# A change to a kernel

A Trainium2 kernel in raw Bass. Each change is traced through the code before it is run; then its result is given, and at the end why.

## The inputs

The reference program's inputs, by name, type and shape:

~~~text
L0_attn_x: float32 [8, 512, 256]
L0_attn_Wq: float32 [256, 256]
L0_attn_bq: float32 [256]
L0_attn_Wk: float32 [256, 256]
L0_attn_bk: float32 [256]
L0_attn_Wv: float32 [256, 256]
L0_attn_bv: float32 [256]
L0_attn_Wo: float32 [256, 256]
L0_attn_bo: float32 [256]
L0_ffn_w_gate: int32 [768, 256]
L0_ffn_w_up: int32 [768, 256]
L0_ffn_w_down: int32 [256, 768]
L1_attn_Wq: float32 [1024, 256]
L1_attn_Wk: float32 [1024, 256]
L1_attn_Wv: float32 [1024, 256]
L1_attn_Wo: float32 [256, 1024]
L1_ffn_W_r: float32 [256, 256]
L1_ffn_W_k: float32 [256, 256]
L1_ffn_W_v: float32 [256, 256]
L1_ffn_mu_r: float32 [256]
L1_ffn_mu_k: float32 [256]
~~~

## The kernel

This version passes the check below. Parts that the changes do not touch are left out, as marked.

~~~python
import numpy as np
import concourse.bass as bass
from concourse import mybir
from contextlib import ExitStack
F32 = mybir.dt.float32
F32R = mybir.dt.float32r
I32 = mybir.dt.int32
BF16 = mybir.dt.bfloat16
ALU = mybir.AluOpType
ACT = mybir.ActivationFunctionType
BATCH, T, D = 8, 512, 256
P = 128
NT = T // P
NC = D // P
EPS = 1e-5
BANK = 512
H0, HD0 = 16, 16
ROW0 = 64
KMAX = 3 * HD0
HID = 768
# ... lines 21 to 28 left out
UNITS = 5
MASKED = -1.0e30
class Signal:
    def __init__(self, sem, per, before=0):
        self.sem, self.per, self.before = sem, per, before
    def at(self, i, n):
        return i * self.per + n + self.before
class Ring:
    def __init__(self, banks, full, free, before=0):
        self.banks, self.full, self.free = banks, full, free
        full.before, free.before = before, before + len(banks)
    def bank(self, n):
        return self.banks[n % len(self.banks)]
    def claim(self, i, n):
        return self.free.at(i, n - len(self.banks) + 1)
    def arrived(self, i, n):
        return self.full.at(i, n + 1)
# ... lines 46 to 64 left out
def program(nc, a):
    x_mid = nc.dram_tensor("x_mid", (BATCH, T, D), F32, kind="Internal").ap()
    tok = lambda ap, i: ap[i].rearrange("(t p) d -> p t d", p=P)
    with ExitStack() as ctx:
        psum = ctx.enter_context(nc.psum_tensor("psum", [P, 8, BANK], F32))
        banks = [psum[:, b, :] for b in range(8)]
        ident = ctx.enter_context(nc.sbuf_tensor("ident", [P, P], F32))
        expo = ctx.enter_context(nc.sbuf_tensor("expo", [P, NT], F32))
        with ExitStack() as memory:
            tail = phase1(nc, ctx, memory, a, x_mid, tok, banks, ident, expo)
        with ExitStack() as memory:
            phase2(nc, ctx, memory, a, x_mid, tok, banks, ident, expo, tail)
class Weights:
    def __init__(self, nc, sem, plan, staging):
        self.nc, self.plan, self.staging, self.slots = nc, plan, staging, len(staging)
        self.loaded = [sem(f"w_loaded{n}") for n in range(self.slots)]
        self.high_done, self.low_done = sem("w_hi"), sem("w_lo")
# ... lines 82 to 85 left out
    def load(self, sp, n):
        if n >= self.slots:
            sp.wait_ge(self.low_done, n - self.slots + 1)
        sp.dma_start(self.raw(n), self.plan[n][0]).then_inc(self.loaded[n % self.slots], 16)
    def high(self, act, n):
        act.wait_ge(self.loaded[n % self.slots], 16 * (n // self.slots + 1))
        self.nc.scalar.activation(self.plan[n][1], self.raw(n), ACT.Copy).then_inc(self.high_done, 1)
    def low(self, dve, n):
        dve.wait_ge(self.high_done, n + 1)
        self.nc.vector.tensor_tensor(self.plan[n][2], self.raw(n), self.plan[n][1].bitcast(F32),
                                     ALU.subtract).then_inc(self.low_done, 1)
class Norm:
# ... lines 98 to 108 left out
    def statistics(self, dve, i, n, src, eps):
# ... lines 110 to 117 left out
        nc.vector.tensor_scalar(self.veps[:], self.mv[:, :, 1], eps, None,
                                ALU.add).then_inc(self.var_ready.sem, 1)
    def gpsimd(self, pool, i, n):
        pool.wait_ge(self.var_ready.sem, self.var_ready.at(i, n + 1))
        self.nc.gpsimd.tensor_tensor(self.rstd[:], self.veps[:], self.expo[:],
                                     ALU.pow).then_inc(self.rstd_ready.sem, 1)
# ... lines 124 to 126 left out
def product(nc, out, terms, chunks):
    todo = [(l, r, c) for c in range(chunks) for l, r in terms]
    for k, (l, r, c) in enumerate(todo):
        last = nc.tensor.matmul(out, l(c), r(c), start=(k == 0), stop=(k == len(todo) - 1))
    return last
def token_major(nc, out, x, w, t, cols, chunks):
    return product(nc, out, [(lambda c, p=p: p[:, c, t * P:(t + 1) * P], lambda c, q=q: q[:, c, cols])
                             for p, q in split_terms(*x, *w)], chunks)
# ... lines 135 to 137 left out
def phase1(nc, ctx, memory, a, x_mid, tok, banks, ident, expo):
    def sb(name, shape, dt=F32):
        return memory.enter_context(nc.sbuf_tensor("l0_" + name, shape, dt))
    def sbr(name, shape, dt=F32):
        return memory.enter_context(nc.sbuf_tensor("l0_" + name, shape, dt, side="right"))
    def sem(name):
        return ctx.enter_context(nc.semaphore("l0_" + name))
    def sig(name, per):
        return Signal(sem(name), per)
    wqkv = [sb("wqkv" + s, [P, NC, 3 * D], F32R) for s in ("_hi", "_lo")]
# ... lines 148 to 150 left out
    b_qkv = sb("b_qkv", [P, 3 * D])
# ... lines 152 to 157 left out
    xin = sb("xin", [P, NT, D])
# ... lines 159 to 162 left out
    v0 = sb("v0", [P, NT, H0, 32])
    rowmax = sb("rowmax", [P, NT, H0])
    maxT = sb("maxT", [4, 2, T], F32R)
    outT = sb("outT", [P, T])
    rden = sb("rden", [P, NT, 4])
    att = sbr("att", [P, NT, D])
    yT = [sbr("yT" + s, [P, NC, T], F32R) for s in ("_hi", "_lo")]
    xn = sbr("xn", [P, NT, D])
    x1 = sbr("x1", [P, NT, D])
# ... lines 172 to 174 left out
    dve_holder = sb("dve_holder", [P, len(banks)])
    act_holder = sb("act_holder", [P, len(banks)])
    norm_x = Norm(nc, sb, sig, expo, "x", 1)
    norm_f = Norm(nc, sbr, sig, expo, "f", 3)
    with nc.sbuf_tensor("l0_staging", [P, 2 * NM, T], F32, side="right") as raw:
        pass
    hT = [sbr("hT" + s, [P, NM, T], F32R) for s in ("_hi", "_lo")]
    slots = 2 * NM * T // HID
    staging = [raw[:].rearrange("p a b -> p (a b)")[:, s * HID:(s + 1) * HID] for s in range(slots)]
    with nc.sbuf_tensor("l0_probs", [P, PSLOTS, UNITS, BANK], F32) as probs:
        pass
    qkb = sb("qkb", [P, NT, 2 * D])
    rot = sb("rot", [P, 2, 2 * D])
# ... lines 188 to 199 stand in the diff
        fill[2 * m + 4] += [("hidden", m)]
        fill[min(2 * m + 5, H0 - 1)] += [("hidden_parts", m)]
    heads = []
    for step in range(4):
        for j in range(4):
            scores = [("score", 2 * (step - 1) + j - 2, u) for u in range(UNITS)] if j >= 2 and step >= 1 else []
            heads += [("max", 4 * step + j)]
            heads += scores[0:3]
            heads += [("maxT", step - 1)] if j == 0 and step >= 1 else []
            heads += fill[4 * step + j]
            heads += [("pv", step - 2)] if j == 1 and step >= 2 else []
            heads += [("outT", step - 2)] if j == 3 and step >= 2 else []
            heads += scores[3:5]
    last = [[("score", p, u) for u in range(UNITS)] for p in (6, 7)]
    heads += [("maxT", 3), ("x_stats",), ("pv", 2), ("down", 0), ("x_norm",)]
    heads += last[0][0:3] + [("down", 1), ("outT", 2)] + last[0][3:5] + last[1][0:3] + [("down", 2)] + last[1][3:5]
# ... lines 216 to 223 stand in the diff
    attention = {name for name, *_ in order} - ffn - first - loading
    def run(pieces, stages):
        for name, *k in order:
            for names, i in stages:
                if name in names and name in pieces:
                    pieces[name](i, *k)
    def program(eng, pieces):
        run(pieces, [(first, 0)])
        run(pieces, [(first, 1), (attention, 0), (loading, 0)])
        with eng.Fori(1, BATCH - 1) as i:
            run(pieces, [(first, i + 1), (attention, i), (ffn, i - 1)])
        run(pieces, [(attention, BATCH - 1), (ffn, BATCH - 2)])
        tail_pieces[eng.engine] = pieces
    tail_pieces = {}
    d_names, s_names, e_names = [], [], []
# ... lines 239 to 260 stand in the diff
    assert all(len(u) % len(r.banks) == 0 for u, r in ((du, ring_d), (su, ring_s), (eu, ring_e)))
    x_loaded = sig("x_loaded", 16)
# ... lines 263 to 273 stand in the diff
    stack_hi = sig("stack_hi", 2 * NT)
    stack_ready = sig("stack_ready", 2 * NT)
    first_max = sig("first_max", H0)
    max_placed = sig("max_placed", 64 * 4)
    masked = sig("masked", 3 * PAIRS)
    rden_ready = sig("rden_ready", 4)
# ... lines 280 to 286 left out
    plan = []
    for c in range(NC):
        plan.append((a["wqkv"][c * P:(c + 1) * P, :], wqkv[0][:, c, :], wqkv[1][:, c, :], False))
    for c in range(NC):
        plan.append((a["wo"][c * P:(c + 1) * P, :], wo[0][:, c, :], wo[1][:, c, :], False))
    for c in range(NC):
        for g in range(2):
            cols = slice(g * HID, (g + 1) * HID)
            plan.append((a["wgu"][c * P:(c + 1) * P, cols], wgu[0][:, c, cols], wgu[1][:, c, cols], True))
    for m in range(NM):
        plan.append((a["wd"][m * P:(m + 1) * P, :], wd[0][:, m, :], wd[1][:, m, :], True))
    weights = Weights(nc, sem, plan, staging)
    block = memory.enter_context(nc.Block())
    @block.sync
    def _(sp):
        sp.dma_start(xin[:], tok(a["x"], 0)).then_inc(x_loaded.sem, 16)
        for n in range(len(plan)):
            weights.load(sp, n)
        def maxima(i):
            for g in range(4):
                sp.wait_ge(ring_s.free.sem, ring_s.free.at(i, su["maxT", g] + 1))
                for j in range(4):
                    row = ROW0 * (j % 2) + KMAX
# ... lines 310 to 316 stand in the diff
            sp.dma_start(tok(x_mid, i), x1[:]).then_inc(x_stored.sem, 16)
        def residual(i, first=False):
            if not first:
                sp.wait_ge(x_stored.sem, x_stored.at(i, 0))
            sp.dma_start(x1[:], tok(a["x"], i)).then_inc(res_loaded.sem, 16)
        next_x(0)
        maxima(0)
        residual(0, first=True)
        with sp.Fori(1, BATCH - 1) as i:
# ... lines 326 to 332 left out
        tail_pieces[sp.engine] = {"store": lambda: store(BATCH - 1),
                                  "stored": lambda: sp.wait_ge(x_stored.sem, x_stored.at(BATCH, 0))}
    @block.gpsimd
    def _(pool):
        nc.gpsimd.memset(ident[:], 0.0).then_inc(consts, 1)
# ... lines 338 to 340 left out
        nc.gpsimd.memset(v0[:], 1.0).then_inc(consts, 1)
        nc.gpsimd.memset(stackq[:].bitcast(F32), 0.0).then_inc(consts, 1)
        nc.gpsimd.memset(stackk[:].bitcast(F32), 0.0).then_inc(consts, 1)
        pool.wait_ge(consts, 7)
        for eye in (ident, identb):
            nc.gpsimd.affine_select(out=eye[:], in_=eye[:], compare_op=ALU.not_equal, fill=1.0, base=0,
                                    pattern=[[-1, P]], channel_multiplier=1).then_inc(consts, 1)
        nc.gpsimd.affine_select(out=causal[:], in_=causal[:], compare_op=ALU.is_ge, fill=MASKED, base=0,
                                pattern=[[-1, P]], channel_multiplier=1).then_inc(consts, 1)
# ... lines 350 to 357 stand in the diff
            r = rot[:, t % 2, :].rearrange("p (h e r) -> p h e r", e=2, r=HD0 // 2)
            for e in range(2):
                s = sin[:, t, 8 * e:8 * e + 8].unsqueeze(1).broadcast_to([P, 2 * H0, 8])
                nc.gpsimd.tensor_tensor(r[:, :, e, :], x[:, :, 1 - e, :], s, ALU.mult).then_inc(rot_ready.sem, 1)
        def parts(i, t):
            pool.wait_ge(stack_hi.sem, stack_hi.at(i, 2 * t + 2))
            for k, (stack, lo) in enumerate(((stackq, 1), (stackk, 2))):
                st = stack[:, t % 2, :].rearrange("p (h r) -> p h r", r=ROW0)
                full = rop[:, t, k * D:(k + 1) * D].rearrange("p (h r) -> p h r", r=HD0)
                nc.gpsimd.tensor_tensor(st[:, :, lo * HD0:(lo + 1) * HD0], full,
                                        st[:, :, 0:HD0].bitcast(F32), ALU.subtract).then_inc(stack_ready.sem, 1)
        def score(i, p, u):
            if u == UNITS - 1:
                pool.wait_ge(ring_s.free.sem, ring_s.free.at(i, su["score", p, u] + 1))
                hold(nc, pool_holder[:, p:p + 1], expo)
                mask_pair(pool, nc, probs[:, p % PSLOTS, :, :], masked)
        def hidden(i, m):
            pool.wait_ge(hid_hi.sem, hid_hi.at(i, m + 1))
            nc.gpsimd.tensor_tensor(hT[1][:, m, :], hid[:, m % 2, :], hT[0][:, m, :].bitcast(F32),
                                    ALU.subtract).then_inc(hid_split.sem, 1)
        def x2(i):
            pool.wait_ge(normed.sem, normed.at(i, NT + NT // 2))
# ... lines 380 to 386 stand in the diff
    @block.scalar
    def _(act):
        act.dma_start(b_qkv[:], a["b_qkv"].partition_broadcast(P)).then_inc(c_loaded, 16)
        act.dma_start(b_o[:], a["b_o"].partition_broadcast(P)).then_inc(c_loaded, 16)
        act.dma_start(cos[:], a["cos"].rearrange("(t p) r -> p t r", p=P)).then_inc(c_loaded, 16)
        act.dma_start(sin[:], a["sin"].rearrange("(t p) r -> p t r", p=P)).then_inc(c_loaded, 16)
        for n in range(NC):
            weights.high(act, n)
        act.wait_ge(consts, 11)
# ... lines 396 to 406 stand in the diff
                act.wait_ge(ring_s.full.sem, ring_s.arrived(i, su["stack", t - 2, "k", 1]))
            for k, (stack, step) in enumerate(((stackq, 2), (stackk, 1))):
                st = stack[:, t % 2, :].rearrange("p (h s r) -> p h s r", s=ROW0 // HD0, r=HD0)
                full = rop[:, t, k * D:(k + 1) * D].rearrange("p (h r) -> p h r", r=HD0)
                nc.scalar.activation(st[:, :, 0:step + 1:step, :],
                                     full.unsqueeze(2).broadcast_to([P, H0, 2, HD0]),
                                     ACT.Copy).then_inc(stack_hi.sem, 1)
        def stack(i, t):
            for k, dst in (("q", qT), ("k", kT)):
                for half in range(2):
                    n = su["stack", t, k, half]
                    act.wait_ge(ring_s.full.sem, ring_s.arrived(i, n))
                    nc.scalar.activation(dst[:, 4 * half:4 * half + 4, t * P:(t + 1) * P],
                                         ring_s.bank(n).rearrange("p (a b) -> p a b", b=P),
                                         ACT.Copy).then_inc(ring_s.free.sem, 1)
        def row_max(i, g):
            n = su["maxT", g]
            act.wait_ge(ring_s.full.sem, ring_s.arrived(i, n))
            nc.scalar.activation(maxT[:, g % 2, :], ring_s.bank(n)[0:4, :], ACT.Copy,
                                 scale=-1.0).then_inc(ring_s.free.sem, 1)
        def score(i, p, u):
            if u == 0 and p >= PSLOTS:
                act.wait_ge(ring_d.full.sem, ring_d.arrived(i, du["pv", (p - PSLOTS) // 2]))
            n = su["score", p, u]
            act.wait_ge(ring_s.full.sem, ring_s.arrived(i, n))
            nc.scalar.activation(probs[:, p % PSLOTS, u, :], ring_s.bank(n), ACT.Exp,
                                 scale=HD0 ** -0.5).then_inc(ring_s.free.sem, 1)
        def y_T(name):
            def high(i, c):
                n = eu[name, c]
                act.wait_ge(ring_e.full.sem, ring_e.arrived(i, n))
                nc.scalar.activation(yT[0][:, c, :], ring_e.bank(n), ACT.Copy).then_inc(yT_hi.sem, 1)
            return high
        def hidden_high(i, m):
            act.wait_ge(ring_e.free.sem, ring_e.free.at(i, eu["up", m] + 1))
            nc.scalar.activation(hT[0][:, m, :], hid[:, m % 2, :], ACT.Copy).then_inc(hid_hi.sem, 1)
        def gate(i, m):
            n = eu["gate", m]
            act.wait_ge(ring_e.full.sem, ring_e.arrived(i, n))
            if m >= 2:
# ... lines 447 to 453 stand in the diff
        for n in range(NC):
            weights.low(dve, n)
        dve.wait_ge(c_loaded, 64)
        dve.wait_ge(consts, 11)
        for b in range(len(ring_d.banks)):
            nc.vector.memset(dve_holder[:, b:b + 1], 0.0).then_inc(ring_d.free.sem, 1)
        for b in range(len(ring_d.banks), len(ring_d.banks) + len(ring_e.banks)):
            nc.vector.memset(dve_holder[:, b:b + 1], 0.0).then_inc(ring_e.free.sem, 1)
        def x_stats(i):
            dve.wait_ge(x_loaded.sem, x_loaded.at(i, 16))
            norm_x.statistics(dve, i, 0, lambda t: xin[:, t, :], EPS)
        def x_norm(i):
# ... lines 466 to 491 stand in the diff
            nc.vector.tensor_tensor(rop[:, t, :], rop[:, t, :], rot[:, t % 2, :], ALU.add).then_inc(rop_ready.sem, 1)
        def row_max(i, h):
            for b, tiles in enumerate(max_tiles):
                n = du["max", h, b]
                dve.wait_ge(ring_d.full.sem, ring_d.arrived(i, n))
                for t, c0 in tiles:
                    nc.vector.tensor_reduce(rowmax[:, t, h:h + 1], ring_d.bank(n)[:, c0:c0 + (t + 1) * P],
                                            mybir.AxisListType.X, ALU.max).then_inc((ring_d.free if t else first_max).sem, 1)
        def pv(i, g):
            n = du["pv", g]
            dve.wait_ge(ring_d.full.sem, ring_d.arrived(i, n))
            nc.vector.tensor_copy(outT[:], ring_d.bank(n)).then_inc(ring_d.free.sem, 1)
        def out_T(i, g):
            n = du["outT", g]
            dve.wait_ge(ring_d.full.sem, ring_d.arrived(i, n))
            view = ring_d.bank(n).rearrange("p (t j r) -> p t j r", t=NT, r=32)
            nc.vector.reciprocal(rden[:].unsqueeze(3), view[:, :, :, HD0:HD0 + 1]).then_inc(rden_ready.sem, 1)
            dve.wait_ge(rden_ready.sem, rden_ready.at(i, g + 1))
            dst = att[:, :, 64 * g:64 * g + 64].rearrange("p t (j r) -> p t j r", r=HD0)
            nc.vector.tensor_tensor(dst, view[:, :, :, 0:HD0], rden[:].unsqueeze(3).broadcast_to([P, NT, 4, HD0]),
                                    ALU.mult).then_inc(ring_d.free.sem, 1)
        def y_T(name):
            def low(i, c):
                n = eu[name, c]
                dve.wait_ge(yT_hi.sem, yT_hi.at(i, (0 if name == "att_T" else NC) + c + 1))
                nc.vector.tensor_tensor(yT[1][:, c, :], ring_e.bank(n), yT[0][:, c, :].bitcast(F32),
                                        ALU.subtract).then_inc(ring_e.free.sem, 1)
            return low
        def o(i, b):
            n = eu["o", b]
            dve.wait_ge(ring_e.full.sem, ring_e.arrived(i, n))
            if b == 0:
                dve.wait_ge(res_loaded.sem, res_loaded.at(i, 16))
            nc.vector.tensor_tensor(xn[:, 2 * b:2 * b + 2, :], ring_e.bank(n).rearrange("p (t d) -> p t d", d=D),
                                    b_o[:].unsqueeze(1).broadcast_to([P, 2, D]), ALU.add).then_inc(ring_e.free.sem, 1)
        def o_stats(i):
            dve.wait_ge(ring_e.free.sem, ring_e.free.at(i, eu["o", 1] + 1))
            norm_f.statistics(dve, i, 0, lambda t: xn[:, t, :], EPS)
        def o_norm(i):
# ... lines 531 to 534 left out
            nc.vector.tensor_tensor(x1[:], x1[:], xn[:], ALU.add).then_inc(x1_ready.sem, 1)
        def x1_stats(i):
            dve.wait_ge(x1_ready.sem, x1_ready.at(i, 1))
            norm_f.statistics(dve, i, 1, lambda t: x1[:, t, :], EPS)
        def x1_norm(i):
# ... lines 540 to 542 left out
        def gate(i, m):
            dve.wait_ge(th_ready.sem, th_ready.at(i, m + 1))
            nc.vector.scalar_tensor_tensor(out=gated[:, m % 2, :], in0=gated[:, m % 2, :], scalar=1.0,
                                           in1=ring_e.bank(eu["gate", m]), op0=ALU.add,
                                           op1=ALU.mult).then_inc(ring_e.free.sem, 1)
        def hidden(i, m):
            n = eu["up", m]
            dve.wait_ge(ring_e.full.sem, ring_e.arrived(i, n))
# ... lines 551 to 554 left out
        unit = 2.0 / WSCALE ** 3
        half = lambda t: ring_e.bank(eu["down", t // 2])[:, (t % 2) * D:(t % 2 + 1) * D]
        def x2_stats(i):
            dve.wait_ge(ring_e.full.sem, ring_e.arrived(i, eu["down", 1]))
            norm_f.statistics(dve, i, 2, half, EPS * unit * unit)
        def x2_norm(i):
            dve.wait_ge(norm_f.rstd_ready.sem, norm_f.rstd_ready.at(i, 3))
# ... lines 562 to 568 stand in the diff
    @block.tensor
    def _(pe):
# ... lines 571 to 591 stand in the diff
                for half in range(2):
                    n = su["stack", t, k, half]
                    pe.wait_ge(ring_s.free.sem, ring_s.claim(i, n))
                    for b in range(4):
                        p = 4 * half + b
                        last = nc.tensor.matmul(ring_s.bank(n)[:, b * P:(b + 1) * P], st[:, t % 2, p * P:(p + 1) * P], identr[:],
                                                start=True, stop=True)
                    last.then_inc(ring_s.full.sem, 1)
        def row_max(i, h):
            if h == 0:
                pe.wait_ge(ring_s.free.sem, ring_s.free.at(i, su["stack", NT - 1, "k", 1] + 1))
            rows = slice(ROW0 * (h % 2), ROW0 * (h % 2) + KMAX)
            for b, tiles in enumerate(max_tiles):
                n = du["max", h, b]
                pe.wait_ge(ring_d.free.sem, ring_d.claim(i, n))
                for t, c0 in tiles:
                    nc.tensor.matmul(ring_d.bank(n)[:, c0:c0 + (t + 1) * P], qT[rows, h // 2, t * P:(t + 1) * P],
                                     kT[rows, h // 2, 0:(t + 1) * P], start=True, stop=False)
                    last = nc.tensor.matmul(ring_d.bank(n)[:, c0 + t * P:c0 + (t + 1) * P], identb[:], causal[:],
                                            start=False, stop=True)
                last.then_inc(ring_d.full.sem, 1)
        def max_T(i, g):
            n = su["maxT", g]
            pe.wait_ge(ring_s.free.sem, ring_s.claim(i, n))
            pe.wait_ge(first_max.sem, first_max.at(i, 4 * g + 4))
            pe.wait_ge(ring_d.free.sem, ring_d.free.at(i, du["max", 4 * g + 3, 2] + 1))
            for t in range(NT):
                last = nc.tensor.transpose(ring_s.bank(n)[0:4, t * P:(t + 1) * P], rowmax[:, t, 4 * g:4 * g + 4], ident[:])
            last.then_inc(ring_s.full.sem, 1)
        def score(i, p, u):
# ... lines 622 to 624 left out
            pe.wait_ge(ring_s.free.sem, ring_s.claim(i, n))
            rows = slice(ROW0 * (p % 2), ROW0 * (p % 2) + KMAX + 1)
            for e in range(2):
                at = 2 * (p // 2) + e
                for kt in range(NT):
                    unit, c0, c1 = unit_cols(e, kt)
                    if unit == u:
                        last = nc.tensor.matmul(ring_s.bank(n)[:, c0:c1], kT[rows, at, kt * P:(kt + 1) * P],
                                                qT[rows, at, kt * P:T], start=True, stop=True)
            last.then_inc(ring_s.full.sem, 1)
        def pv(i, g):
            n = du["pv", g]
            pe.wait_ge(ring_d.free.sem, ring_d.claim(i, n))
            pe.wait_ge(masked.sem, masked.at(i, 3 * (2 * g + 2)))
            for kt in range(NT):
                for j in range(4):
                    h = 4 * g + j
                    u, c0, c1 = unit_cols(j // 2, kt)
                    last = nc.tensor.matmul(ring_d.bank(n)[32 * j:32 * j + 32, kt * P:T], v0[:, kt, h, :],
                                            probs[:, (2 * g + j % 2) % PSLOTS, u, c0:c1], start=(kt == 0),
                                            stop=(kt == NT - 1), tile_position=(0, 32 * j))
            last.then_inc(ring_d.full.sem, 1)
        def out_T(i, g):
            n = du["outT", g]
            pe.wait_ge(ring_d.free.sem, ring_d.claim(i, n))
            pe.wait_ge(ring_d.free.sem, ring_d.free.at(i, du["pv", g] + 1))
            for t in range(NT):
                last = nc.tensor.transpose(ring_d.bank(n)[:, t * P:(t + 1) * P], outT[:, t * P:(t + 1) * P], ident[:])
            last.then_inc(ring_d.full.sem, 1)
        def y_T(name, src):
            def transposes(i, c):
                n = eu[name, c]
                pe.wait_ge(ring_e.free.sem, ring_e.claim(i, n))
# ... lines 658 to 661 left out
                for t in range(NT):
                    last = nc.tensor.transpose(ring_e.bank(n)[:, t * P:(t + 1) * P], src[:, t, c * P:(c + 1) * P], ident[:])
                last.then_inc(ring_e.full.sem, 1)
            return transposes
        def o(i, b):
            n = eu["o", b]
            pe.wait_ge(ring_e.free.sem, ring_e.claim(i, n))
            pe.wait_ge(ring_e.free.sem, ring_e.free.at(i, eu["att_T", NC - 1] + 1))
            for t in (2 * b, 2 * b + 1):
                last = token_major(nc, ring_e.bank(n)[:, (t % 2) * D:(t % 2 + 1) * D], yT, wo, t, slice(0, D), NC)
            last.then_inc(ring_e.full.sem, 1)
        def hidden_half(name, k):
            def products(i, m):
                n = eu[name, m]
                if name == "gate" and m == 0:
                    pe.wait_ge(ring_e.free.sem, ring_e.free.at(i, eu["x1_T", NC - 1] + 1))
                else:
                    pe.wait_ge(ring_e.free.sem, ring_e.claim(i, n))
                cols = slice(k * HID + m * P, k * HID + (m + 1) * P)
                width_major(nc, ring_e.bank(n), yT, wgu, cols, NC).then_inc(ring_e.full.sem, 1)
            return products
        def down(i, t):
            n = eu["down", t // 2]
            if t == 0:
                pe.wait_ge(hid_split.sem, hid_split.at(i, NM))
            if t % 2 == 0:
                pe.wait_ge(ring_e.free.sem, ring_e.claim(i, n))
# ... lines 689 to 695 stand in the diff
def phase2(nc, ctx, memory, a, x_mid, tok, banks, ident, expo, tail):
    def sb(name, shape, dt=F32):
        return memory.enter_context(nc.sbuf_tensor("l1_" + name, shape, dt))
    def sbr(name, shape, dt=F32):
        return memory.enter_context(nc.sbuf_tensor("l1_" + name, shape, dt, side="right"))
    def sem(name):
        return ctx.enter_context(nc.semaphore("l1_" + name))
    def sig(name, per):
        return Signal(sem(name), per)
# ... lines 705 to 707 left out
    wo = [sb("wo" + s, [P, NP1, D], F32R) for s in ("_hi", "_lo")]
    wrkv = [sb("wrkv" + s, [P, NC, 3 * D], F32R) for s in ("_hi", "_lo")]
    mu = sb("mu", [P, 2, NC])
    xin = sb("xin", [P, NT, D])
    xT = [sb("xT" + s, [P, NC, T], F32R) for s in ("_hi", "_lo")]
# ... lines 713 to 735 left out
    norm_x = Norm(nc, sb, sig, expo, "x", 1)
# ... lines 737 to 739 left out
    values = [("v", t, b) for t in range(NT) for b in range(2)]
    order = [("att_last",)] + values[0:2] + [("q", 0)] + values[2:3] + [("o_last",), ("k", 0)] + values[3:5]
    order += [("o_stats",)] + values[5:6] + [("o_norm",)]
    early = {3: [("x3_T", 0)], 6: [("r", 1)]}
    fill = {1: values[6:8] + [("x3_stats",)], 2: [("x3_norm",)], 3: [("x3_T", 1), ("mix", 0)], 4: [("mix", 1)],
# ... lines 745 to 767 left out
    high = lambda *numbers: [("high", n) for n in numbers]
    low = lambda *numbers: [("low", n) for n in numbers]
# ... lines 770 to 774 left out
    def program(eng, pieces):
        for name, *k in tail_order:
            if name in tail_pieces[eng.engine]:
                tail_pieces[eng.engine][name](BATCH - 1, *k)
            for added, *k in between.get((name, *k), []):
                if added in pieces:
                    pieces[added](0, *k)
        if "ready" in pieces:
            pieces["ready"]()
        run(pieces, [(first, 1), (attention, 0)])
        with eng.Fori(1, BATCH - 1) as i:
            run(pieces, [(first, i + 1), (attention, i), (mixing, i - 1)])
        run(pieces, [(attention, BATCH - 1), (mixing, BATCH - 2)])
        run(pieces, [(mixing, BATCH - 1)])
    du = uses([u for u in order if u[0] in ("x_T", "q", "k", "pv", "den")])
    su = uses([u for u in order if u[0] in ("v", "score")])
    fu = uses([u for u in order if u[0] in ("x3_T", "r", "key", "out")])
    ou = uses([("o", 0), ("o", 1)])
    ring_d = Ring(banks[0:3], sig("d_full", len(du)), sig("d_free", len(du)), before=NT)
    ring_s = Ring(banks[3:5], sig("s_full", len(su)), sig("s_free", len(su)))
# ... lines 795 to 799 left out
    xn_ready = sig("xn_ready", NT)
    xT_hi = sig("xT_hi", NT)
# ... lines 802 to 823 left out
    plan = []
# ... lines 825 to 829 left out
    weights = Weights(nc, sem, plan, staging)
    block = memory.enter_context(nc.Block())
    @block.sync
    def _(sp):
        sp.dma_start(xin[:], tok(x_mid, 0)).then_inc(x_loaded.sem, 16)
# ... lines 835 to 838 left out
        def next_x(i):
            sp.wait_ge(ring_d.full.sem, ring_d.arrived(i - 1, du["x_T", NT - 1]))
            sp.dma_start(xin[:], tok(x_mid, i + 1)).then_inc(x_loaded.sem, 16)
        def store(i):
            sp.wait_ge(x4_ready.sem, x4_ready.at(i, 1))
            sp.dma_start(tok(a["out"], i), x3[:]).then_inc(x_stored.sem, 16)
        def residual(i, first=False):
            if not first:
                sp.wait_ge(x_stored.sem, x_stored.at(i, 0))
            sp.dma_start(x3[:], tok(x_mid, i)).then_inc(res_loaded.sem, 16)
# ... lines 849 to 857 left out
        sp.wait_ge(x_stored.sem, x_stored.at(BATCH, 0))
    @block.gpsimd
    def _(pool):
        def score(i, p, u):
            if u == UNITS - 1:
# ... lines 863 to 869 left out
                if p >= 2:
                    pool.wait_ge(ring_d.full.sem, ring_d.arrived(i, du["den", p - 2]))
                pool.wait_ge(masked.sem, masked.at(i, 3 * p + 3))
                nc.gpsimd.tensor_tensor(total, tile0, tile1, ALU.add).then_inc(summed.sem, 1)
                pool.wait_ge(summed.sem, summed.at(i, 3 * p + 1))
                nc.gpsimd.tensor_tensor(total[:, :, P:3 * P], total[:, :, P:3 * P], tile2, ALU.add).then_inc(summed.sem, 1)
                pool.wait_ge(summed.sem, summed.at(i, 3 * p + 2))
                nc.gpsimd.tensor_tensor(total[:, :, 2 * P:3 * P], total[:, :, 2 * P:3 * P], tile3, ALU.add).then_inc(summed.sem, 1)
# ... lines 878 to 901 left out
    def _(act):
        act.dma_start(mu[:], a["mu"]).then_inc(c_loaded, 16)
        for b in range(len(ring_s.banks)):
            nc.scalar.activation(act_holder[:, b:b + 1], expo[:, 0:1], ACT.Copy).then_inc(ring_s.free.sem, 1)
        def x_T(i, t):
            n = du["x_T", t]
            act.wait_ge(ring_d.full.sem, ring_d.arrived(i - 1, n))
            nc.scalar.activation(xT[0][:, :, t * P:(t + 1) * P],
                                 ring_d.bank(n)[:, 0:NC * P].rearrange("p (c q) -> p c q", c=NC),
                                 ACT.Copy).then_inc(xT_hi.sem, 1)
        def v(i, t, b):
            n = su["v", t, b]
            act.wait_ge(ring_s.full.sem, ring_s.arrived(i, n))
            nc.scalar.activation(v1[:, t, 8 * b:8 * b + 8, 0:HD1], ring_s.bank(n).rearrange("p (h r) -> p h r", r=HD1),
                                 ACT.Copy).then_inc(ring_s.free.sem, 1)
        def projected(name, dst):
            def high(i, p):
                n = du[name, p]
                act.wait_ge(ring_d.full.sem, ring_d.arrived(i, n))
                for e in range(2):
                    half = slice(64 * e, 64 * e + 64)
                    nc.scalar.activation(dst[half, p % 2, e, :], ring_d.bank(n)[half, :], ACT.Copy).then_inc(proj_hi.sem, 1)
            return high
        def score(i, p, u):
# ... lines 926 to 933 left out
                act.wait_ge(ring_s.free.sem, ring_s.free.at(i, su["score", p, 2 if u == UNITS - 2 else u] + 1))
# ... lines 935 to 953 left out
    def _(dve):
# ... lines 955 to 959 left out
        def x_stats(i):
            dve.wait_ge(x_loaded.sem, x_loaded.at(i, 16))
            norm_x.statistics(dve, i, 0, lambda t: xin[:, t, :], EPS)
        def x_norm(i):
# ... lines 964 to 966 left out
        def x_T(i, t):
            n = du["x_T", t]
            dve.wait_ge(xT_hi.sem, xT_hi.at(i, t + 1))
            cols = slice(t * P, (t + 1) * P)
            nc.vector.tensor_tensor(xT[1][:, :, cols], ring_d.bank(n)[:, 0:NC * P].rearrange("p (c q) -> p c q", c=NC),
                                    xT[0][:, :, cols].bitcast(F32), ALU.subtract).then_inc(ring_d.free.sem, 1)
        def q(i, p):
            n, slot = du["q", p], p % 2
            dve.wait_ge(proj_hi.sem, proj_hi.at(i, 4 * p + 2))
            for e in range(2):
                half, other = slice(64 * e, 64 * e + 64), slice(64 - 64 * e, 128 - 64 * e)
                low = nc.vector.tensor_tensor(qs[other, slot, e, :], ring_d.bank(n)[half, :], qs[half, slot, e, :].bitcast(F32),
                                              ALU.subtract)
            low.then_inc(ring_d.free.sem, 1)
        def k(i, p):
# ... lines 982 to 984 left out
            for e, (half, other) in enumerate(halves):
                low = nc.vector.tensor_tensor(kl[half, slot, e, :], ring_d.bank(n)[half, :], ks[half, slot, e, :].bitcast(F32),
# ... lines 987 to 996 left out
            nc.vector.tensor_tensor(att[:], att[:], ring_d.bank(du["pv", p]), ALU.mult).then_inc(ring_d.free.sem, 2)
        o_half = lambda t: ring_o.bank(t // 2)[:, (t % 2) * D:(t % 2 + 1) * D]
        def o_stats(i):
            dve.wait_ge(ring_o.full.sem, ring_o.arrived(i, 1))
            norm_f.statistics(dve, i, 0, o_half, EPS)
        def o_norm(i):
# ... lines 1003 to 1060 left out
    def _(pe):
# ... lines 1062 to 1064 left out
        def x_T(i, t):
            n = du["x_T", t]
            pe.wait_ge(ring_d.free.sem, ring_d.claim(i - 1, n))
            pe.wait_ge(xn_ready.sem, xn_ready.at(i, t + 1))
            for c in range(NC):
                last = nc.tensor.transpose(ring_d.bank(n)[:, c * P:(c + 1) * P], xin[:, t, c * P:(c + 1) * P], ident[:])
            last.then_inc(ring_d.full.sem, 1)
        def v(i, t, b):
            n = su["v", t, b]
            if n == 0:
                pe.wait_ge(ring_d.free.sem, ring_d.free.at(i - 1, du["x_T", NT - 1] + 1))
            pe.wait_ge(ring_s.free.sem, ring_s.claim(i, n))
            token_major(nc, ring_s.bank(n), xT, wv, t, slice(b * BANK, (b + 1) * BANK), NC).then_inc(ring_s.full.sem, 1)
# ... lines 1078 to 1083 left out
        def score(i, p, u):
# ... lines 1085 to 1088 left out
            for e in range(2):
                for kt in range(NT):
                    unit, c0, c1 = unit_cols(e, kt)
                    if unit == u:
# ... lines 1093 to 1095 left out
                        last = nc.tensor.matmul(bank, kl[:, slot, e, kt * P:(kt + 1) * P], qs[:, slot, e, kt * P:T],
                                                start=False, stop=True)
            last.then_inc(ring_s.full.sem, 1)
        def pv(i, p):
# ... lines 1100 to 1102 left out
            for kt in range(NT):
                for e in range(2):
                    u, c0, c1 = unit_cols(e, kt)
                    last = nc.tensor.matmul(ring_d.bank(n)[64 * e:64 * e + 64, kt * P:T], v1[:, kt, 2 * p + e, :],
# ... lines 1107 to 1109 left out
        def den(i, p):
# ... lines 1111 to 1113 left out
            for cols in (slice(0, P), slice(P, T)):
                for e in range(2):
                    weights = keysum[:, p % 2, e, :] if cols.start else probs[:, p % 2, unit_cols(e, 0)[0], cols]
                    last = nc.tensor.matmul(ring_d.bank(n)[64 * e:64 * e + 64, cols], ones[:], weights,
                                            start=True, stop=True, tile_position=(0, 64 * e))
            last.then_inc(ring_d.full.sem, 1)
        def o(i, p):
# ... lines 1121 to 1123 left out
            for t in range(NT):
                terms = split_terms(*attT, *wo)
                for k, (l, r) in enumerate(terms):
                    ends = p == NP1 - 1 and t % 2 == 1 and k == len(terms) - 1
                    last = nc.tensor.matmul(ring_o.bank(t // 2)[:, (t % 2) * D:(t % 2 + 1) * D],
# ... lines 1129 to 1132 left out
        def x3_T(i, c):
# ... lines 1134 to 1136 left out
            for t in range(NT):
                last = nc.tensor.transpose(ring_f.bank(n)[:, t * P:(t + 1) * P], xn[:, t, c * P:(c + 1) * P], ident[:])
            last.then_inc(ring_f.full.sem, 1)
        def tokens(name, x, cols, ready, count):
            def products(i, b):
# ... lines 1142 to 1144 left out
                for t in (2 * b, 2 * b + 1):
                    last = token_major(nc, ring_f.bank(n)[:, (t % 2) * D:(t % 2 + 1) * D], x, wrkv, t, cols, NC)
# ... lines 1147 to 1180 left out
~~~

## The check

Each version is built for the chip and then run in the instruction-level simulator with its race detector on. The run must end, and the outputs must be finite and agree with the reference within bounds. A version can fail by a data race, a semaphore race, a deadlock, NaN or inf, wrong values, a read of memory that it has not written, or a refusal by the build. The simulator fills memory that was never written with NaN and refuses most reads of bytes that still belong to an earlier tile. The race detector takes semaphore waits and drains, with what follows from them, as order. Queue order serves between TensorE's matmuls and transposes, except in the row-tile case below; on another engine it does not order a compute instruction's write after an earlier compute instruction's read, whatever the distance. It also counts as data races, when nothing orders them, two engines on one PSUM bank and 32-partition quadrant, reads included; two matmuls from different row tiles of one tiling mode into one bank and quadrant; and two Pool instructions in which different Q7 cores both read or both write the same 16 partitions, the cores being counted from each operand's start partition. A wait on an engine's compute instruction covers its earlier compute instructions. Most reads of SBUF or PSUM bytes last written under another tensor's name are refused, padding included.

## Change 1, to the kernel above

~~~diff
--- before.py
+++ after.py
@@ -188,12 +188,13 @@
     rop = sb("rop", [P, NT, 2 * D])
     xT = [sb("xT" + s, [P, NC, T], F32R) for s in ("_hi", "_lo")]
     sb("probs_rest", [P, PSLOTS * UNITS * BANK - (4 + 4 * NT) * D - 2 * NC * T])
-    front = [("qkv", 0), ("qkv", 1), ("rope", 0), ("parts", 0), ("att_T", 0), ("att_T", 1), ("qkv", 2), ("rope", 1),
-             ("qkv", 3), ("parts", 1), ("rope", 2), ("o", 0), ("o", 1), ("rope", 3), ("stack", 0), ("o_stats",), ("parts", 2),
-             ("stack", 1), ("parts", 3), ("o_norm",), ("stack", 2), ("x1_stats",), ("stack", 3)]
+    front = [("qk", 0), ("qk", 1), ("bias", 0), ("v", 0), ("bias", 1), ("rope", 0), ("parts", 0), ("att_T", 0), ("att_T", 1),
+             ("qk", 2), ("bias", 2), ("rope", 1), ("qk", 3), ("parts", 1), ("v", 1), ("bias", 3), ("rope", 2), ("o", 0),
+             ("parts", 2), ("rope", 3), ("o", 1), ("stack", 0), ("parts", 3), ("stack", 1), ("o_stats",), ("stack", 2),
+             ("o_norm",), ("stack", 3), ("x1_stats",)]
     fill = [[] for _ in range(H0)]
-    fill[0] = [("x1_norm",)]
-    fill[1] = [("x1_T", 0), ("x1_T", 1)]
+    fill[0] = [("v_bias", 0), ("x1_norm",)]
+    fill[1] = [("x1_T", 0), ("x1_T", 1), ("v_bias", 1)]
     for m in range(NM):
         fill[2 * m + 2] += [("gate", m)]
         fill[2 * m + 3] += [("gated", m), ("up", m)]
@@ -216,8 +217,8 @@
     heads += [("down", 3), ("x2_stats",), ("pv", 3), ("outT", 3)]
     loads = [("load", n) for n in range(NC, 2 * NC + 2 * NC + NM)]
     for n in range(0, len(loads), 2):
-        front[6 + 2 * n:6 + 2 * n] = loads[n:n + 2]
-    order = front + heads + [("x_T", b) for b in range(2)] + [("x2_norm",), ("loaded",)]
+        front[7 + 2 * n:7 + 2 * n] = loads[n:n + 2]
+    order = front + heads + [("x_T", t) for t in range(NT)] + [("x2_norm",), ("loaded",)]
     ffn = {"att_T", "o", "o_stats", "o_norm", "x1_stats", "x1_norm", "x1_T", "gate", "up", "gated", "hidden", "hidden_parts", "down", "x2_stats", "x2_norm"}
     first = {"x_stats", "x_norm", "x_T"}
     loading = {"load", "loaded"}
@@ -239,22 +240,20 @@
     for name, *k in order:
         if name in ("x_T", "pv", "outT"):
             d_names.append((name, *k))
-        elif name == "qkv":
-            d_names += [("qk", *k), ("v", *k)]
         elif name == "max":
             d_names += [("max", *k, b) for b in range(3)]
         elif name == "stack":
             s_names += [("stack", *k, which, half) for which in ("q", "k") for half in range(2)]
         elif name == "maxT":
             s_names.append(("maxT", *k))
-        elif name == "score":
+        elif name in ("qk", "v", "score"):
             s_names.append((name, *k))
         elif name in ("att_T", "x1_T", "o", "gate", "up"):
             e_names.append((name, *k))
         elif name == "down" and k[0] % 2 == 0:
             e_names.append(("down", k[0] // 2))
     du, su, eu = uses(d_names), uses(s_names), uses(e_names)
-    ring_d = Ring(banks[0:3], sig("d_full", len(du)), sig("d_free", len(du)), before=2)
+    ring_d = Ring(banks[0:3], sig("d_full", len(du)), sig("d_free", len(du)), before=NT)
     ring_s = Ring(banks[3:6], sig("s_full", len(su)), sig("s_free", len(su)))
     ring_e = Ring(banks[6:8], sig("e_full", len(eu)), sig("e_free", len(eu)))
     max_tiles = (((0, 0), (1, P)), ((2, 0),), ((3, 0),))
@@ -263,11 +262,13 @@
     res_loaded = sig("res_loaded", 16)
     x_stored = sig("x_stored", 16)
     xn_ready = sig("xn_ready", NT)
-    xT_hi = sig("xT_hi", 2)
+    xT_hi = sig("xT_hi", NT)
     yn_ready = sig("yn_ready", NT)
     yT_hi = sig("yT_hi", 2 * NC)
     x1_ready = sig("x1_ready", 1)
     x2_ready = sig("x2_ready", 1)
+    biased = sig("biased", NT)
+    v_biased = sig("v_biased", 2)
     rope_cos = sig("rope_cos", NT)
     rot_ready = sig("rot_ready", 2 * NT)
     rop_ready = sig("rop_ready", NT)
@@ -310,7 +311,7 @@
                     sp.dma_start(qT[row:row + 1, 2 * g + j // 2, :].bitcast(F32),
                                  maxT[j:j + 1, g % 2, :].bitcast(F32)).then_inc(max_placed.sem, 16)
         def next_x(i):
-            sp.wait_ge(ring_d.full.sem, ring_d.arrived(i - 1, du["x_T", 1]))
+            sp.wait_ge(ring_d.full.sem, ring_d.arrived(i - 1, du["x_T", NT - 1]))
             sp.dma_start(xin[:], tok(a["x"], i + 1)).then_inc(x_loaded.sem, 16)
         def store(i):
             sp.wait_ge(x2_ready.sem, x2_ready.at(i, 1))
@@ -350,8 +351,8 @@
         ones = stackk[:].rearrange("p s (h r) -> p (s h) r", r=ROW0)[:, :, KMAX:KMAX + 1]
         nc.gpsimd.memset(ones.bitcast(F32), 1.0).then_inc(consts, 1)
         pool.wait_ge(c_loaded, 64)
-        def qkv(i, t):
-            pool.wait_ge(ring_d.free.sem, ring_d.free.at(i, du["qk", t] + 1))
+        def bias(i, t):
+            pool.wait_ge(biased.sem, biased.at(i, t + 1))
             if t >= 2:
                 pool.wait_ge(rop_ready.sem, rop_ready.at(i, t - 1))
             x = qkb[:, t, :].rearrange("p (h e r) -> p h e r", e=2, r=HD0 // 2)
@@ -380,7 +381,7 @@
             pool.wait_ge(ring_e.free.sem, ring_e.free.at(i, eu["down", 1] + 1))
             nc.gpsimd.tensor_tensor(x1[:], x1[:], xn[:], ALU.add).then_inc(x2_ready.sem, 1)
         program(pool, {
-            "x_stats": lambda i: norm_x.gpsimd(pool, i, 0), "qkv": qkv, "parts": parts, "score": score,
+            "x_stats": lambda i: norm_x.gpsimd(pool, i, 0), "bias": bias, "parts": parts, "score": score,
             "o_stats": lambda i: norm_f.gpsimd(pool, i, 0), "x1_stats": lambda i: norm_f.gpsimd(pool, i, 1),
             "hidden_parts": hidden, "x2_stats": lambda i: norm_f.gpsimd(pool, i, 2), "x2_norm": x2})
         tail_pieces[pool.engine]["hidden_done"] = lambda: pool.wait_ge(hid_split.sem, hid_split.at(BATCH, 0))
@@ -396,11 +397,21 @@
         nc.scalar.activation(identr[:], ident[:], ACT.Copy).then_inc(identr_ready, 1)
         for b in range(len(ring_s.banks)):
             nc.scalar.activation(act_holder[:, b:b + 1], expo[:, 0:1], ACT.Copy).then_inc(ring_s.free.sem, 1)
-        def x_T(i, b):
-            n = du["x_T", b]
+        def x_T(i, t):
+            n = du["x_T", t]
             act.wait_ge(ring_d.full.sem, ring_d.arrived(i - 1, n))
-            nc.scalar.activation(xT[0][:, :, 2 * b * P:2 * (b + 1) * P], ring_d.bank(n).rearrange("p (c q) -> p c q", c=NC),
+            nc.scalar.activation(xT[0][:, :, t * P:(t + 1) * P],
+                                 ring_d.bank(n)[:, 0:NC * P].rearrange("p (c q) -> p c q", c=NC),
                                  ACT.Copy).then_inc(xT_hi.sem, 1)
+        def qk(i, t):
+            n = su["qk", t]
+            act.wait_ge(ring_s.full.sem, ring_s.arrived(i, n))
+            nc.scalar.activation(qkb[:, t, :], ring_s.bank(n), ACT.Copy).then_inc(ring_s.free.sem, 1)
+        def v(i, b):
+            n = su["v", b]
+            act.wait_ge(ring_s.full.sem, ring_s.arrived(i, n))
+            nc.scalar.activation(v0[:, 2 * b:2 * b + 2, :, 0:HD0].rearrange("p t h r -> p (t h) r"),
+                                 ring_s.bank(n).rearrange("p (h r) -> p h r", r=HD0), ACT.Copy).then_inc(ring_s.free.sem, 1)
         def parts(i, t):
             act.wait_ge(rop_ready.sem, rop_ready.at(i, t + 1))
             if t >= 2:
@@ -447,7 +458,7 @@
                 act.wait_ge(ring_e.free.sem, ring_e.free.at(i, eu["up", m - 2] + 1))
             nc.scalar.activation(gated[:, m % 2, :], ring_e.bank(n), ACT.Tanh,
                                  scale=0.5 * WSCALE).then_inc(th_ready.sem, 1)
-        program(act, {"load": lambda i, n: weights.high(act, n), "x_T": x_T, "parts": parts, "stack": stack, "maxT": row_max, "score": score,
+        program(act, {"load": lambda i, n: weights.high(act, n), "x_T": x_T, "qk": qk, "v": v, "parts": parts, "stack": stack, "maxT": row_max, "score": score,
                       "att_T": y_T("att_T"), "x1_T": y_T("x1_T"), "gate": gate, "hidden_parts": hidden_high})
     @block.vector
     def _(dve):
@@ -466,26 +477,26 @@
             dve.wait_ge(norm_x.rstd_ready.sem, norm_x.rstd_ready.at(i, 1))
             for t in range(NT):
                 norm_x.apply(xin[:, t, :], xin[:, t, :], t).then_inc(xn_ready.sem, 1)
-        def x_T(i, b):
-            n = du["x_T", b]
-            dve.wait_ge(xT_hi.sem, xT_hi.at(i, b + 1))
-            cols = slice(2 * b * P, 2 * (b + 1) * P)
-            nc.vector.tensor_tensor(xT[1][:, :, cols], ring_d.bank(n).rearrange("p (c q) -> p c q", c=NC),
+        def x_T(i, t):
+            n = du["x_T", t]
+            dve.wait_ge(xT_hi.sem, xT_hi.at(i, t + 1))
+            cols = slice(t * P, (t + 1) * P)
+            nc.vector.tensor_tensor(xT[1][:, :, cols], ring_d.bank(n)[:, 0:NC * P].rearrange("p (c q) -> p c q", c=NC),
                                     xT[0][:, :, cols].bitcast(F32), ALU.subtract).then_inc(ring_d.free.sem, 1)
-        def qkv(i, t):
-            n = du["qk", t]
-            dve.wait_ge(ring_d.full.sem, ring_d.arrived(i, n))
-            nc.vector.tensor_tensor(qkb[:, t, :], ring_d.bank(n), b_qkv[:, 0:2 * D], ALU.add).then_inc(ring_d.free.sem, 1)
-            n = du["v", t]
-            dve.wait_ge(ring_d.full.sem, ring_d.arrived(i, n))
-            nc.vector.tensor_tensor(
-                v0[:, t, :, 0:HD0], ring_d.bank(n)[:, 0:D].rearrange("p (h r) -> p h r", r=HD0),
-                b_qkv[:, 2 * D:3 * D].rearrange("p (h r) -> p h r", r=HD0), ALU.add).then_inc(ring_d.free.sem, 1)
-            dve.wait_ge(ring_d.free.sem, ring_d.free.at(i, du["qk", t] + 1))
+        def bias(i, t):
+            dve.wait_ge(ring_s.free.sem, ring_s.free.at(i, su["qk", t] + 1))
+            nc.vector.tensor_tensor(qkb[:, t, :], qkb[:, t, :], b_qkv[:, 0:2 * D], ALU.add).then_inc(biased.sem, 1)
+            dve.wait_ge(biased.sem, biased.at(i, t + 1))
             c16 = cos[:, t, :].unsqueeze(1).broadcast_to([P, 2 * H0, HD0])
             nc.vector.tensor_tensor(rop[:, t, :].rearrange("p (h r) -> p h r", r=HD0),
                                     qkb[:, t, :].rearrange("p (h r) -> p h r", r=HD0),
                                     c16, ALU.mult).then_inc(rope_cos.sem, 1)
+        def v_bias(i, b):
+            dve.wait_ge(ring_s.free.sem, ring_s.free.at(i, su["v", b] + 1))
+            values = v0[:, 2 * b:2 * b + 2, :, 0:HD0]
+            bias_v = b_qkv[:, 2 * D:3 * D].rearrange("p (h r) -> p h r", r=HD0)
+            nc.vector.tensor_tensor(values, values, bias_v.unsqueeze(1).broadcast_to([P, 2, H0, HD0]),
+                                    ALU.add).then_inc(v_biased.sem, 1)
         def rope(i, t):
             dve.wait_ge(rot_ready.sem, rot_ready.at(i, 2 * t + 2))
             dve.wait_ge(rope_cos.sem, rope_cos.at(i, t + 1))
@@ -562,7 +573,7 @@
             for t in range(NT):
                 norm_f.apply(xn[:, t, :], half(t), t).then_inc((normed, ring_e.free)[t % 2].sem, 1)
         program(dve, {
-            "load": lambda i, n: weights.low(dve, n), "x_stats": x_stats, "x_norm": x_norm, "x_T": x_T, "qkv": qkv, "rope": rope, "max": row_max, "pv": pv,
+            "load": lambda i, n: weights.low(dve, n), "x_stats": x_stats, "x_norm": x_norm, "x_T": x_T, "bias": bias, "v_bias": v_bias, "rope": rope, "max": row_max, "pv": pv,
             "outT": out_T, "att_T": y_T("att_T"), "x1_T": y_T("x1_T"), "o": o, "o_stats": o_stats, "o_norm": o_norm,
             "x1_stats": x1_stats, "x1_norm": x1_norm, "gated": gate, "hidden": hidden,
             "x2_stats": x2_stats, "x2_norm": x2_norm})
@@ -571,21 +582,24 @@
         pe.wait_ge(consts, 11)
         pe.wait_ge(identr_ready, 1)
         pe.wait_ge(weights.low_done, NC)
-        def x_T(i, b):
-            n = du["x_T", b]
+        def x_T(i, t):
+            n = du["x_T", t]
             pe.wait_ge(ring_d.free.sem, ring_d.claim(i - 1, n))
-            pe.wait_ge(xn_ready.sem, xn_ready.at(i, 2 * b + 2))
+            pe.wait_ge(xn_ready.sem, xn_ready.at(i, t + 1))
             for c in range(NC):
-                for t in range(2):
-                    last = nc.tensor.transpose(ring_d.bank(n)[:, (2 * c + t) * P:(2 * c + t + 1) * P],
-                                               xin[:, 2 * b + t, c * P:(c + 1) * P], ident[:])
+                last = nc.tensor.transpose(ring_d.bank(n)[:, c * P:(c + 1) * P], xin[:, t, c * P:(c + 1) * P], ident[:])
             last.then_inc(ring_d.full.sem, 1)
-        def qkv(i, t):
-            pe.wait_ge(ring_d.free.sem, ring_d.free.at(i - 1, du["x_T", t // 2] + 1))
-            for n, cols in ((du["qk", t], slice(0, 2 * D)), (du["v", t], slice(2 * D, 3 * D))):
-                pe.wait_ge(ring_d.free.sem, ring_d.claim(i, n))
-                last = token_major(nc, ring_d.bank(n)[:, 0:cols.stop - cols.start], xT, wqkv, t, cols, NC)
-                last.then_inc(ring_d.full.sem, 1)
+        def qk(i, t):
+            n = su["qk", t]
+            pe.wait_ge(ring_d.free.sem, ring_d.free.at(i - 1, du["x_T", t] + 1))
+            pe.wait_ge(ring_s.free.sem, ring_s.claim(i, n))
+            token_major(nc, ring_s.bank(n), xT, wqkv, t, slice(0, 2 * D), NC).then_inc(ring_s.full.sem, 1)
+        def v(i, b):
+            n = su["v", b]
+            pe.wait_ge(ring_s.free.sem, ring_s.claim(i, n))
+            for t in (2 * b, 2 * b + 1):
+                last = token_major(nc, ring_s.bank(n)[:, (t % 2) * D:(t % 2 + 1) * D], xT, wqkv, t, slice(2 * D, 3 * D), NC)
+            last.then_inc(ring_s.full.sem, 1)
         def stack(i, t):
             pe.wait_ge(stack_ready.sem, stack_ready.at(i, 2 * t + 2))
             for k, st in (("q", stackq), ("k", stackk)):
@@ -689,7 +703,7 @@
             last = token_major(nc, ring_e.bank(n)[:, (t % 2) * D:(t % 2 + 1) * D], hT, wd, t, slice(0, D), NM)
             if t % 2:
                 last.then_inc(ring_e.full.sem, 1)
-        program(pe, {"loaded": lambda i: pe.wait_ge(weights.low_done, len(plan)), "x_T": x_T, "qkv": qkv, "stack": stack, "max": row_max, "maxT": max_T, "score": score, "pv": pv,
+        program(pe, {"loaded": lambda i: pe.wait_ge(weights.low_done, len(plan)), "x_T": x_T, "qk": qk, "v": v, "stack": stack, "max": row_max, "maxT": max_T, "score": score, "pv": pv,
                      "outT": out_T, "att_T": y_T("att_T", att), "x1_T": y_T("x1_T", xn), "o": o, "gate": hidden_half("gate", 0),
                      "up": hidden_half("up", 1), "down": down})
     return [piece for piece in order if piece[0] in ffn], tail_pieces
~~~

### Trace

1. The hunks, in order.
- `front`: `qkv` splits into `qk`, `v`, `bias`; `v_bias` enters `fill[0]` and `fill[1]`.
- Loads are inserted at `7 + 2 * n`; `x_T` runs for t in 0..3.
- Name lists: `qk` and `v` move from `du` to `su`; `ring_d` gets `before=NT`.
- Signals: `xT_hi` per NT; new `biased` (NT) and `v_biased` (2).
- SP `next_x` waits on `du["x_T", NT - 1]`.
- Pool `qkv` becomes `bias`, waiting on `biased`.
- ACT: `x_T` per tile; new `qk` copies a ring_s bank to `qkb`; new `v` copies a ring_s bank to `v0`.
- DVE: `x_T` per tile; `bias` adds in place on `qkb`; `v_bias` adds in place on `v0`.
- PE: `x_T` per tile; `qk` and `v` write ring_s banks.

2. Ring counts against the assert. Old `du`: x_T 2, qk/v 8, max 48, pv 4, outT 4 = 66. New `du`: 4 + 48 + 4 + 4 = 60, divisible by 3. Old `su`: stack 16, maxT 4, score 8 x 5 = 40, total 60. New `su`: 60 + 4 qk + 2 v = 66, divisible by 3. `eu` keeps its names; only their places in `front` move. The assert holds.

3. ring_d offsets. `full.before` = 4, `free.before` = 7. x_T has n = 56..59. In the prologue, `claim(-1, 56)` = -60 + 54 + 7 = 1, then 2, 3, 4; three memsets give 3, and 4 comes from DVE `x_T(0, 0)`. `arrived(-1, 56)` = -60 + 57 + 4 = 1, the first transpose group. PE `qk(0, 0)` waits `free.at(-1, 57)` = 4, the DVE subtract of tile 0; `qk(0, 3)` waits 7. `next_x(0)` waits `arrived(-1, 59)` = 4. For i = 7, `qk(7, 3)` waits 360 + 60 + 7 = 427, the x_T uses made in trip i = 6. The counts line up.

4. `xT` for PE `v`. It has no ring_d wait of its own. `v(i, 0)` reads tiles 0, 1 and follows `qk(i, 1)`, which waited for tile 1's DVE subtract, itself behind `xT_hi`. `v(i, 1)` follows `qk(i, 3)`. Both reads are covered.

5. ring_s use order: qk0 (n=0), qk1 (1), v0 (2), qk2 (3), qk3 (4), v1 (5), stacks from 6. `claim(0, 0)` = -2 + 3 = 1, met by the holder copies. Each bank is read by ACT alone and freed by ACT. Two groups in one bank in `v` run one after the other, so the second `start=True` clears bits only of a finished group whose data stay. No deadlock appears in front: ACT `qk(2)`, `qk(3)`, `v(1)` wait only on PE uses earlier in the order.

6. Aliasing: `probs` is released and `qkb`, `rot`, `rop`, `xT` take its bytes. Does ACT `qk(i, 0)` write `qkb` after PE's last `pv(i-1, 3)` read `probs`? It waits `ring_s.full` for PE `qk(i, 0)`, issued after `pv(i-1, 3)`, and a wait on an engine's compute instruction covers its earlier compute instructions. Pool's masks precede that pv through `masked`. ACT's own `score` writes of trip i-1 reach it through pv as well. In the other direction, scores of trip i wait on PE, behind `stack_ready`, behind `rop_ready`, so DVE's and Pool's reads of `qkb` are done. `qkb` is written under its name by ACT before DVE `bias` reads it, via `free.at(i, su["qk", t] + 1)`.

7. `bias`: DVE add, then `dve.wait_ge(biased.sem, biased.at(i, t + 1))` before the cos product; Pool waits the same value. For i = 3, t = 2 that is 15, the fifteenth add. `rot` reuse: Pool `bias(2)` waits `rop_ready.at(i, 1)` (rope 0, earlier in order); `bias(3)` waits rope 1, also earlier. ACT `parts(2)` waits for `stack(0)`? The printed wait is `ring_s.arrived(i, su["stack", t - 2, "k", 1])`, so `parts(2)` needs PE `stack(0)`. In the new order `("parts", 2)` stands before `("stack", 0)`. PE `stack(0)` needs `stack_ready` 2 from Pool `parts(0)`, and claims of ring_s banks.

8. Following that wait. `stack(0)` uses n = 6, 7, 8, 9 (q0, q1, k0, k1). ACT `parts(2)` waits `arrived(i, 9)`. PE use 9 needs `claim(i, 9)` = `free.at(i, 7)`, that is, the free of use 6 (use n's free is count n + 1). Check with i = 0: `free.before` = 3, claim = 7 + 3 = 10; the holder copies give 3, and uses 0..5 give 9. The tenth increment comes from ACT's `stack(0)` copy of use 6. ACT's program in the new order is qk0, qk1, v0, parts0, qk2, qk3, parts1, v1, parts2, stack0, with att_T and weight loads between. ACT sits at `parts(2)`'s `wait_ge` for full count 10, before it issues the `stack(0)` copies. PE writes uses 6, 7, 8 (claims 7, 8, 9 are met), raising full to 9, then waits for free 10. Only ACT increments `ring_s.free`. The old order had `("stack", 0), ("o_stats",), ("parts", 2)`, so ACT freed those banks first. The inserted loads do not swap the two: insertion keeps the relative order. ACT waits on PE and PE waits on ACT in the second `run`, trip i = 0, on every schedule. The wait line at 407 follows `if t >= 2:` directly in the diff context, so it belongs to `parts`.

9. Any fault before that point? PE `o` is skipped at i = 0 since `ffn` is not in that run. Loads: ACT `weights.high` waits on SP loads, which wait on DVE `low_done`; DVE's `bias` and `rope` between them depend only on earlier items. New operands: ACT `v` writes `v0[:, 2b:2b+2, :, 0:16]` as `p (t h) r`, 32 x 16 with step 32; t steps 16 x 32 = 512, so the merge is regular, and the bank view is 32 x 16. DVE `v_bias` uses four dimensions with a zero-step broadcast on SBUF inputs starting at partition 0. Steps 3 to 7 found no race among accesses issued before the stall.

10. Remaining place: `v_biased` is incremented, and no printed line waits on it. PE `pv` reads `v0`; it comes after `max_T(0)`, which waits `first_max.at(i, 4)` from DVE `row_max(3)`, issued after `v_bias(1)`, so that wait covers the adds. `v_bias` would be ordered, but it lies past the stall and is never reached.

11. Weighing. Ring sizes, offsets, aliasing and operands close. The one fault is certain: ACT `parts(0, 2)` waits for ring_s full count 10, PE's use 9 waits for free count 10, and that free is ACT's later `stack` copy. It strikes in the first batch, before any output is stored. The forecast is a deadlock.

Verdict before the run: it deadlocks (chance of passing: 3 in 100).

### Result

The version deadlocked.

~~~text
DeadlockException: Deadlock detected!
simulate(): machine quiescent with 43 timeline(s) still parked — deadlock:
  core 0 I-1410: parked on SemWait { wait: SyncWait { sync_type: semaphore, id: 108, ant_name: Some("l0_d_full"), wait_mode: sem_ge_imm, wait_value: Some(5), wait_reg: None }, receive_overhead_ns: 7 }
  core 0 I-229: parked on SemWait { wait: SyncWait { sync_type: semaphore, id: 128, ant_name: Some("l0_stack_hi"), wait_mode: sem_ge_imm, wait_value: Some(6), wait_reg: None }, receive_overhead_ns: 35 }
[cut]
~~~

## Trying a fix

Step 8 found it. Pool `parts(0, 2)` is parked on `l0_stack_hi` at 2 * 2 + 2 = 6, and DVE `row_max(0, 0)` on `l0_d_full` at 0 + 1 + 4 = 5. `("parts", 3)` likewise precedes `("stack", 1)`, so both stacks move ahead.

~~~diff
--- before.py
+++ after.py
@@ -191,5 +191,5 @@
     front = [("qk", 0), ("qk", 1), ("bias", 0), ("v", 0), ("bias", 1), ("rope", 0), ("parts", 0), ("att_T", 0), ("att_T", 1),
              ("qk", 2), ("bias", 2), ("rope", 1), ("qk", 3), ("parts", 1), ("v", 1), ("bias", 3), ("rope", 2), ("o", 0),
-             ("parts", 2), ("rope", 3), ("o", 1), ("stack", 0), ("parts", 3), ("stack", 1), ("o_stats",), ("stack", 2),
+             ("stack", 0), ("parts", 2), ("rope", 3), ("o", 1), ("stack", 1), ("parts", 3), ("o_stats",), ("stack", 2),
              ("o_norm",), ("stack", 3), ("x1_stats",)]
     fill = [[] for _ in range(H0)]
~~~

ACT now drains the banks of `stack(0)` and `stack(1)` before `parts(2)` and `parts(3)` wait for their last uses. Each printed wait in `front` then looks back in the common order. Ring use order, 60, 66 and the order of the `ffn` pieces are unchanged. The left-out lines and accesses past the stall, such as `v_bias` and the second phase, could hide another fault, though the printed chains cover `v_bias`. Chance of passing: 88 in 100.

The patched version passed the check.

The pass bears out the cycle that step 8 found and shows no second fault in the simulator; the patched version was not run on a chip. The patch cures the fault and keeps the split of `qkv`. It gives up the place of `("o", 1)` before `("stack", 0)` in the PE order. The one hunk also mends `("parts", 3)`, which no run tested alone. The forecast leaned in part on left-out lines.

## Why change 1 failed

The rule comes from the code: `stack(t)` makes four ring_s uses on three banks, so PE's fourth needs ACT's copy of the first, and ACT must reach that copy before any wait for the fourth. In the kernel before the change each `stack(t - 2)` stood before `parts(t)`.

A chip would hang too (not run): the cycle is in the semaphore counts, and the Trainium skill's "Debugging Trainium Hangs" lists unsatisfiable semaphore waits as a cause of hangs.

The trace in hindsight. Step 8 decided it, by the real cause, and its counts recount correctly. Step 5 is false in "No deadlock appears in front": the cycle lies in `front`, as steps 7 and 8 then found. Step 8's "with att_T and weight loads between" is wrong for i = 0, where `att_T` belongs to `ffn` and does not run. The trace missed the like cycle at `("parts", 3)` before `("stack", 1)`: use 13 needs free count 14, ACT's later copy of use 10. Step 11's "The one fault" is therefore false too: the order held two such cycles. The patched version still has no printed wait on `v_biased`, which agrees with step 10 in the simulator. Step 2 rested on the left-out `uses`, step 6 on the left-out `PSLOTS`.

To carry over. When a shared piece order is rearranged, check every wait on a ring's `full` count that holds up, directly or through another engine, the engine that frees the banks: before a wait for use n, that engine must have issued its freeing copy of use n minus the number of banks. Copies of later uses may come after the wait.
